# A change to a kernel

A Trainium2 kernel in raw Bass. Each change is traced through the code before it is run; then its result is given, and at the end why.

## The inputs

From the reference program:

~~~python
kernel_name = 'mk_gnn_resnorm_d2_gnn_r32_6c8cea'
~~~

The reference program's inputs, by name, type and shape:

~~~text
x: float32 [3125, 128]
src: int32 [103125]
dst: int32 [103125]
edge_attr_3: float32 [103125, 3]
edge_weight: float32 [103125]
L0_gnn_Wq: float32 [128, 128]
L0_gnn_bq: float32 [128]
L0_gnn_Wk: float32 [128, 128]
L0_gnn_bk: float32 [128]
L0_gnn_Wv: float32 [128, 128]
L0_gnn_bv: float32 [128]
L0_gnn_Wskip: float32 [128, 128]
L0_gnn_bskip: float32 [128]
L0_gnn_Wout: float32 [128, 128]
L0_gnn_bout: float32 [128]
L0_gnn_ln1_w: float32 [128]
L0_gnn_ln1_b: float32 [128]
L0_gnn_W1: float32 [512, 128]
L0_gnn_b1: float32 [512]
L0_gnn_W2: float32 [128, 512]
L0_gnn_b2: float32 [128]
L0_gnn_ln2_w: float32 [128]
L0_gnn_ln2_b: float32 [128]
L1_gnn_W_up0: float32 [32, 32]
L1_gnn_W_up1: float32 [32, 32]
L1_gnn_mlp_w0: float32 [8, 64]
L1_gnn_mlp_b0: float32 [64]
L1_gnn_mlp_w1: float32 [64, 64]
L1_gnn_mlp_b1: float32 [64]
L1_gnn_mlp_w2: float32 [64, 128]
L1_gnn_mlp_b2: float32 [128]
L1_gnn_W_out0: float32 [64, 32]
L1_gnn_W_out1: float32 [64, 32]
~~~

## The kernel

This version passes the check below. Parts that the changes do not touch are left out, as marked.

~~~python
from contextlib import ExitStack
import concourse.bass as bass
from concourse import mybir
import numpy as np
P = 128
F32 = mybir.dt.float32
BF16 = mybir.dt.bfloat16
I32 = mybir.dt.int32
U32 = mybir.dt.uint32
ALU = mybir.AluOpType
ACT = mybir.ActivationFunctionType
AX = mybir.AxisListType
ET = mybir.EngineType
N, E, D, H, C, HID = 3125, 103125, 128, 4, 32, 512
EPS = 1e-5
NB = 8
QT = 4
SLOTS = 4
BODY = QT * SLOTS
ITERS = -(-E // (P * BODY))
NT = ITERS * BODY
TC = -(-NT // P)
TPAD = TC * P
NODE_TILES = -(-(N + P) // P)
NW = NODE_TILES * P
NCH = 7
CW = -(-N // (NCH * 2)) * 2
GE = NT * P // 16
BIG = 1e38
QC = QT * P
assert NCH * CW <= NW and CW <= 512 and NT * P >= E and TPAD >= NT
K_ID, K_IOTA, K_COL, K_NEGB, K_LN, K_EPS = 0, 128, 256, 257, 258, 259
K_N = 260
V_BSKIP, V_BOUT, V_L1W, V_L1B, V_L2W, V_L2B, V_B2, V_B1, V_MB0, V_MB1 = 0, 1, 2, 3, 4, 5, 6, 7, 11, 12
V_N = 13
W_SKIP, W_OUT, W_1, W_2, W_UP, W_M1, W_M2, W_OA, W_OB, W_M0 = 0, 128, 256, 768, 1280, 1408, 1536, 1664, 1792, 1920
W_N = 2048
def build(nc, a, out):
    with ExitStack() as ctx:
        def sb(name, shape, dt=F32):
            return ctx.enter_context(nc.sbuf_tensor(name, shape, dt))
        def sem(name):
            return ctx.enter_context(nc.semaphore(name))
        def slot_sems(name, n=SLOTS):
            return [sem(f"{name}{i}") for i in range(n)]
        def dram(name, shape, dt=F32):
            return nc.dram_tensor(name, shape, dt, kind="Internal").ap()
        q_tab = dram("q_tab", [NW, D])
        kv_tab = dram("kv_tab", [NW, 2 * D])
        up_tab = dram("up_tab", [NW, D])
        v_edges = dram("v_edges", [P, NT * D])
        emb_rows = dram("emb_rows", [NB, NT * P])
        carry_in = dram("carry_in", [2 * H * TC, P])
# ... lines 54 to 59 left out
        xT = sb("xT", [P, NW])
# ... lines 61 to 67 left out
        acc = sb("acc", [P, 2, NW])
# ... lines 69 to 78 left out
        work = sb("work", [P, 2, QC])
        arena = sb("arena", [P, 4 * NW])
        small = sb("small", [P, P + 2 * H * TC])
        ones_mean = sb("ones_mean", [P, P])
# ... lines 83 to 85 left out
        ps = ctx.enter_context(nc.psum_tensor("ps", [P, 8, 512], F32))
        ident = consts[:, K_ID:K_ID + P]
        iota = consts[:, K_IOTA:K_IOTA + P]
        def vec(j, n=1):
            return vecs[:, j:j + n]
        def wt(off, n=P):
            return weights[:, off:off + n]
# ... lines 93 to 108 left out
        exb, msg0, hot_b = [arena[:, j * SLOTS * QC:(j + 1) * SLOTS * QC].rearrange("p (s t f) -> p s t f", s=SLOTS, t=QT)
                            for j in range(3)]
        R = [arena[:, j * NW:(j + 1) * NW] for j in range(4)]
        hbuf = rows[:].rearrange("p a b c -> p (a b c)")
        MA = arena[:, 0:2 * QC].rearrange("p (b t f) -> p b t f", b=2, t=QT)
        MB = arena[:, 2 * QC:4 * QC].rearrange("p (b t f) -> p b t f", b=2, t=QT)
        h1s = arena[:, 4 * QC:6 * QC].rearrange("p (b n) -> p b n", b=2)
# ... lines 116 to 133 left out
        v_in, exb_ready, hot_ready, msg_ready, sum_ready, acc_step = (
            slot_sems("v_in"), sem("exb_ready"), sem("hot_ready"), sem("msg_ready"), sem("sum_ready"), sem("acc_step"))
        acc_zero, pad_zero, b2_in = sem("acc_zero"), sem("pad_zero"), sem("b2_in")
        conv_a, conv_b, conv, skip_mm, skip_sb, out1_mm = sem("conv_a"), sem("conv_b"), sem("conv"), sem("skip_mm"), sem("skip_sb"), sem("out1_mm")
        ln_in, mean_mm, centred, squared, var_mm, std, inv, scaled, ln_out = (
            sem("ln_in"), sem("mean_mm"), sem("centred"), sem("squared"), sem("var_mm"), sem("std"), sem("inv"), sem("scaled"), sem("ln_out"))
        h_mm, h_sb, mlp_mm = sem("h_mm"), sem("h_sb"), sem("mlp_mm")
        up_mm, up_sb, up_out = sem("up_mm"), sem("up_sb"), slot_sems("up_out", 2)
# ... lines 142 to 146 left out
        square_ready, square2_ready, rel_ready, acc_step_z = sem("square_ready"), sem("square2_ready"), sem("rel_ready"), sem("acc_step_z")
        sum2_ready, acc2_step, acc2_zero = sem("sum2_ready"), sem("acc2_step"), sem("acc2_zero")
        fin_mm, fin_out = sem("fin_mm"), sem("fin_out")
        def loop(eng, body):
            body(0, True)
            with eng.Fori(1, ITERS) as i:
                body(i, False)
        def loop_ahead(eng, body):
            body(0, True, False)
            with eng.Fori(1, ITERS - 1) as i:
                body(i, False, False)
            body(ITERS - 1, False, True)
        STAGES = 8
        def stage(t):
            return rowsf[:, (t % STAGES) * 3 * D:(t % STAGES + 1) * 3 * D]
        def stages_of(b):
            return len(range(b, NODE_TILES, STAGES))
        def node_cols(j):
            return slice(j * CW, (j + 1) * CW)
        dst_flat = a["dst_flat"]
        block = ctx.enter_context(nc.Block())
        @block.sync
        def _(sp):
            sp.dma_start(wqkv[:], a["wqkv"]).then_inc(ld["x"], 16)
            sp.dma_start(bqkv[:], a["bqkv"].partition_broadcast(P)).then_inc(ld["x"], 16)
            for j in range(2):
                cs = slice(j * NW // 2, (j + 1) * NW // 2)
                sp.dma_start(xT[:, cs], a["xT"][:, cs]).then_inc(ld_x[j], 16)
            sp.dma_start(dst_i[:], a["dst_col"]).then_inc(ld["graph"], 16)
            sp.dma_start(base_i[:], a["dst_first"].partition_broadcast(P)).then_inc(ld["graph"], 16)
# ... lines 177 to 213 left out
            sp.wait_ge(c_scan, 2)
            sp.dma_start(carry_out[0:H * TC].rearrange("(h c) p -> h (c p)", h=H), rowout[:, 0, 0:TPAD]).then_inc(c_back, 16)
            sp.dma_start(carry_out[H * TC:].rearrange("(h c) p -> h (c p)", h=H), rowout[:, 1, 1:TPAD + 1]).then_inc(c_back, 16)
            sp.wait_ge(c_back, 32)
            sp.dma_start(small[0:2 * H * TC, 0:P], carry_out).then_inc(c_back, 16)
            sp.wait_ge(bprep, 6)
            for k in range(3):
                sp.dma_start(b2rows[k:k + 1, :], b2p[0:1, k, :]).then_inc(b2_in, 16)
            sp.wait_ge(back_sb, TC)
            def loads_v(i, first):
                for s in range(SLOTS):
                    if not first:
                        sp.wait_ge(msg_ready, SLOTS * i + s - SLOTS + 1)
                    sp.dma_start(rows[:, s, :, 0:D], v_edges[:, bass.ds((i * BODY + s * QT) * D, QT * D)]
                                 .rearrange("p (t f) -> p t f", t=QT)).then_inc(v_in[s], 16)
            loop(sp, loads_v)
            for t in range(NODE_TILES):
                sp.wait_ge(up_sb, t + 1)
                sp.dma_start(up_tab[t * P:(t + 1) * P, :], work[:, t % 2, 0:D]).then_inc(up_out[t % 2], 16)
            sp.wait_ge(emb_out, 16 * 16)
            def loads_e(i, first):
                for u in range(2):
                    if not first:
                        sp.wait_ge(h1_mm, 2 * i + u - 1)
                    for half in range(2):
                        sp.dma_start(embb[half * NB:(half + 1) * NB, u, :],
                                     emb_rows[:, bass.ds((i * BODY + (2 * u + half) * QT) * P, QC)]).then_inc(e_in[u], 16)
            loop(sp, loads_e)
            for j in range(NCH):
                sp.wait_ge(ln_out, 3 * NCH + j + 1)
                w = min(CW, N - j * CW)
                sp.dma_start(out[:, j * CW:j * CW + w], R[1][:, j * CW:j * CW + w]).then_inc(fin_out, 16)
            sp.wait_ge(fin_out, 16 * NCH)
        def gather_loop(pool, table, width, landed, ready, release):
            limit, zero = pool.alloc_register(f"limit_{width}"), pool.alloc_register(f"zero_{width}")
            pool.reg_mov(limit, N)
            pool.reg_mov(zero, 0)
            def body(i, first):
                for s in range(SLOTS):
                    pool.wait_ge(ready, SLOTS * i + s + 1)
                    if not first:
                        release(i, s)
                    pool.reg_add(limit, limit, zero)
                    for k in range(QT):
                        nc.gpsimd.indirect_dma_start(
                            rows[:, s, k, 0:width], None, table,
                            bass.IndirectOffsetOnAxis(idx[:, s, k:k + 1].bitcast(U32), 0),
                            bounds_check=limit).then_inc(landed[s], 16)
            loop(pool, body)
        @block.gpsimd
        def _(pool):
            for b in range(STAGES):
                pool.wait_ge(qkv_out[b], 32 * stages_of(b))
            def release_kv(i, s):
                pool.wait_ge(prod_ready, SLOTS * i + s - SLOTS + 1)
                pool.wait_ge(v_out[s], 16 * i)
            gather_loop(pool, kv_tab, 2 * D, kv_in, idx_ready, release_kv)
            def weighted(i, first):
                for s in range(SLOTS):
                    q = SLOTS * i + s
                    pool.wait_ge(exb_ready, q + 1)
                    pool.wait_ge(v_in[s], 16 * (i + 1))
                    if not first:
                        pool.wait_ge(sum_ready, QT * (q - SLOTS + 1))
                    nc.gpsimd.tensor_tensor(msg0[:, s], rows[:, s, :, 0:D], exb[:, s], ALU.mult).then_inc(msg_ready, 1)
            loop(pool, weighted)
            for b in range(2):
                pool.wait_ge(up_out[b], 16 * (NODE_TILES // 2))
            def release_up(i, s):
                pool.wait_ge(g_used, SLOTS * i + s - SLOTS + 1)
            gather_loop(pool, up_tab, D, g_in, idx2_ready, release_up)
        @block.tensor
        def _(pe):
            pe.wait_ge(ld["x"], 32)
            for t in range(NODE_TILES):
                if t % (NODE_TILES // 2) == 0:
                    pe.wait_ge(ld_x[t // (NODE_TILES // 2)], 16)
                if t >= 2:
                    pe.wait_ge(qkv_sb, t - 1)
                pe.matmul(ps[:, t % 2, 0:3 * D], xT[:, t * P:(t + 1) * P], wqkv[:], start=True, stop=True).then_inc(qkv_mm, 1)
            pe.wait_ge(qkv_sb, NODE_TILES)
            def queries(i, first):
                for s in range(SLOTS):
                    pe.wait_ge(hotT_ready, SLOTS * i + s + 1)
                    if not first:
                        pe.wait_ge(prod_ready, SLOTS * i + s - SLOTS + 1)
                    for k in range(QT):
                        mm = pe.matmul(ps[:, s, k * P:(k + 1) * P], hot[:, s % 2, k, :], qwin[:, s, k, :], start=True, stop=True)
                    mm.then_inc(qe_ready, 1)
# ... lines 303 to 320 left out
            for c in range(TC):
                if c >= 4:
                    pe.wait_ge(back_sb, c - 3)
                for h in range(H):
                    mm = pe.transpose(ps[:, c % 4, h * P:(h + 1) * P], sc_t[:, h, c * P:(c + 1) * P], ident)
                mm.then_inc(back_mm, 1)
            pe.wait_ge(back_sb, TC)
            def sums(i, first):
                for s in range(SLOTS):
# ... lines 330 to 332 left out
                    if not first:
                        pe.wait_ge(acc_step, QT * (SLOTS * (i - 1) + s + 1) + 1)
                        pe.wait_ge(acc_step_z, QT * (SLOTS * (i - 1) + s + 1) + 1)
                    for k in range(QT):
                        for m, left in enumerate((msg0, exb)):
                            mm = pe.matmul(ps[:, 2 * s + k // 2, (2 * (k % 2) + m) * P:(2 * (k % 2) + m + 1) * P],
                                           left[:, s, k, :], hot_b[:, s, k, :], start=True, stop=True)
                        mm.then_inc(sum_ready, 1)
            loop(pe, sums)
            def by_chunk(weight, x, wait, done, banks):
                for j in range(NCH):
                    wait(j)
                    pe.matmul(ps[:, banks[j % len(banks)], 0:CW], weight, x[:, node_cols(j)], start=True, stop=True).then_inc(done, 1)
            def skip_wait(j):
                if j == 0:
                    pe.wait_ge(acc_step, QT * SLOTS * ITERS + 1)
                if j >= 2:
                    pe.wait_ge(skip_sb, j - 1)
            by_chunk(wt(W_SKIP), xT, skip_wait, skip_mm, (0, 1))
            def out1_wait(j):
                pe.wait_ge(skip_sb, j + 1)
                if j >= 2:
                    pe.wait_ge(ln_in, j - 1)
            by_chunk(wt(W_OUT), R[0], out1_wait, out1_mm, (2, 3))
            def layer_norm(n):
                for j in range(NCH):
                    g = n * NCH + j
                    pe.wait_ge(ln_in, g + 1)
                    if g >= 2:
                        pe.wait_ge(centred, g - 1)
                    pe.matmul(ps[:, 4 + g % 2, 0:CW], ones_mean[:], R[1][:, node_cols(j)], start=True, stop=True).then_inc(mean_mm, 1)
                for j in range(NCH):
                    g = n * NCH + j
                    pe.wait_ge(squared, g + 1)
                    if g >= 2:
                        pe.wait_ge(std, g - 1)
                    pe.matmul(ps[:, 6 + g % 2, 0:CW], ones_mean[:], R[2][:, node_cols(j)], start=True, stop=True).then_inc(var_mm, 1)
            layer_norm(0)
            for j in range(NCH):
                pe.wait_ge(ln_out, j + 1)
                for m in range(HID // P):
                    n = j * 4 + m
                    if n >= 2:
                        pe.wait_ge(h_sb, n - 1)
                    pe.matmul(ps[:, n % 2, 0:CW], wt(W_1 + m * P), R[1][:, node_cols(j)], start=True, stop=True).then_inc(h_mm, 1)
                pe.wait_ge(h_sb, 4 * (j + 1))
                if j >= 2:
                    pe.wait_ge(ln_in, NCH + j - 1)
                for m in range(HID // P):
                    mm = pe.matmul(ps[:, 2 + j % 2, 0:CW], wt(W_2 + m * P), hbuf[:, ((j % 2) * 4 + m) * CW:((j % 2) * 4 + m + 1) * CW],
                                   start=(m == 0), stop=(m == HID // P - 1))
                mm.then_inc(mlp_mm, 1)
            layer_norm(1)
            layer_norm(2)
            pe.wait_ge(ln_out, 3 * NCH)
            for t in range(NODE_TILES):
                if t >= 2:
                    pe.wait_ge(up_sb, t - 1)
                pe.matmul(ps[:, t % 2, 0:D], xT[:, t * P:(t + 1) * P], wt(W_UP), start=True, stop=True).then_inc(up_mm, 1)
            pe.wait_ge(up_sb, NODE_TILES)
            def hidden1(i, u, n):
                pe.wait_ge(e_in[u], 32 * (i + 1))
                if not (isinstance(n, int) and n == 0):
                    pe.wait_ge(h1_sb, n)
                pe.matmul(ps[:, 0, :], weights[0:2 * NB, W_M0:W_M0 + P], embb[0:2 * NB, u, :], start=True, stop=True).then_inc(h1_mm, 1)
            def hidden2(u, n):
                pe.wait_ge(h1_sb, n + 1)
                if not (isinstance(n, int) and n == 0):
                    pe.wait_ge(h2_sb, n)
                pe.matmul(ps[:, 1, :], wt(W_M1), h1s[:, u, :], start=True, stop=True).then_inc(h2_mm, 1)
            def edge_weights(i, first, s):
                pe.wait_ge(h2_sb, 2 * i + s // 2 + 1)
# ... lines 405 to 441 left out
            for j in range(NCH):
                if j == 0:
                    pe.wait_ge(acc2_step, QT * SLOTS * ITERS + 1)
                if j >= 2:
                    pe.wait_ge(ln_in, 3 * NCH + j - 1)
                pe.matmul(ps[:, j % 2, 0:CW], wt(W_OA), acc[:, 0, node_cols(j)], start=True, stop=False)
                pe.matmul(ps[:, j % 2, 0:CW], wt(W_OB), acc[:, 1, node_cols(j)], start=False, stop=True).then_inc(fin_mm, 1)
            layer_norm(3)
        @block.scalar
        def _(act):
            def indices(i, s, ready):
                nc.scalar.copy(idx[:, s, :], src_col[:, bass.ds(i * BODY + s * QT, QT)]).then_inc(ready, 1)
            act.wait_ge(ld["src"], 16)
            for s in range(SLOTS):
# ... lines 456 to 485 left out
            for s in range(SLOTS):
                act.wait_ge(v_out[s], 16 * ITERS)
            def one_hots(i, s, n, to, squares, ready):
                for k in range(n):
                    op = nc.scalar.activation(to[:, k, :], iota, ACT.Square, bias=nrel[:, bass.ds(i * BODY + s * QT + k, 1)])
                op.then_inc(squares, 1)
                act.wait_ge(squares, SLOTS * i + s + 1)
                nc.scalar.activation(to[:, 0:n, :], to[:, 0:n, :], ACT.Relu, bias=1.0, scale=-1.0).then_inc(ready, 1)
            act.wait_ge(rel_ready, 1)
            def spread(i, first):
                for s in range(SLOTS):
                    if not first:
                        act.wait_ge(sum_ready, QT * (SLOTS * (i - 1) + s + 1))
                    nc.scalar.copy(exb[:, s].rearrange("p t (h c) -> p (t h) c", h=H),
                                   alpha[:, bass.ds(i * BODY + s * QT, QT), :].rearrange("p t h -> p (t h)").unsqueeze(2)
                                   .to_broadcast([P, QT * H, C])).then_inc(exb_ready, 1)
                    one_hots(i, s, QT - 1, hot_b[:, s], square_ready, hot_ready)
            loop(act, spread)
            def layer_norm(n):
                for j in range(NCH):
                    act.wait_ge(centred, n * NCH + j + 1)
                    nc.scalar.activation(R[2][:, node_cols(j)], R[1][:, node_cols(j)], ACT.Square).then_inc(squared, 1)
                for j in range(NCH):
                    g = n * NCH + j
                    act.wait_ge(var_mm, g + 1)
                    nc.scalar.activation(R[2][:, node_cols(j)], ps[:, 6 + g % 2, 0:CW], ACT.Sqrt,
                                         bias=consts[:, K_EPS:K_EPS + 1]).then_inc(std, 1)
            layer_norm(0)
            for j in range(NCH):
                if j >= 2:
                    act.wait_ge(mlp_mm, j - 1)
                for m in range(HID // P):
                    n = 4 * j + m
                    act.wait_ge(h_mm, n + 1)
                    nc.scalar.activation(hbuf[:, ((j % 2) * 4 + m) * CW:((j % 2) * 4 + m + 1) * CW], ps[:, n % 2, 0:CW], ACT.Relu,
                                         bias=vec(V_B1 + m)).then_inc(h_sb, 1)
            layer_norm(1)
            layer_norm(2)
            for t in range(NODE_TILES):
                act.wait_ge(up_mm, t + 1)
                if t >= 2:
                    act.wait_ge(up_out[t % 2], 16 * (t // 2))
                nc.scalar.mul(work[:, t % 2, 0:D], ps[:, t % 2, 0:D], 1.0 / np.sqrt(32).item()).then_inc(up_sb, 1)
            act.wait_ge(acc2_zero, 1)
            for s in range(SLOTS):
                indices(0, s, idx2_ready)
            def silu1(u, n):
                act.wait_ge(h1_mm, n + 1)
                if not (isinstance(n, int) and n < 2):
                    act.wait_ge(h2_mm, n - 1)
                nc.scalar.activation(h1s[:, u, :], ps[:, 0, :], ACT.Silu, bias=vec(V_MB0)).then_inc(h1_sb, 1)
            def silu2(u, n):
                act.wait_ge(h2_mm, n + 1)
                if not (isinstance(n, int) and n < 2):
                    act.wait_ge(w_mm, 2 * n - 2)
                nc.scalar.activation(h2s[:, u, :], ps[:, 1, :], ACT.Silu, bias=vec(V_MB1)).then_inc(h2_sb, 1)
            def edge_units(i, first, last):
                for u in range(2):
# ... lines 544 to 560 left out
        def _(dve):
# ... lines 562 to 578 left out
            def radius():
                dve.wait_ge(ld["r"], 16 * 16)
                v.tensor_scalar(emb_m, emb, 1.0, 1e4, ALU.is_gt, ALU.mult).then_inc(r_clip, 1)
                dve.wait_ge(r_clip, 1)
                v.tensor_scalar(emb, emb, 0.0, 1.0, ALU.max, ALU.min).then_inc(r_clip, 1)
                dve.wait_ge(r_clip, 2)
                v.tensor_tensor(emb, emb, emb_m, ALU.add).then_inc(r_clip, 1)
# ... lines 586 to 644 left out
            K = H * TC
# ... lines 646 to 698 left out
            def bases(i, s, n=QT):
                _, base = nc.values_load_multi_w_load_instructions(
                    base_i[0:1, bass.ds(i * BODY + s * QT, n)], engines=(ET.DVE,), min_val=0, max_val=N,
                    skip_runtime_bounds_check_because="destinations are node numbers")
                return base
            def add_tile(i, s, k, base, bank, ready, step):
                t = QT * (SLOTS * i + s) + k
                if k % 2 == 0:
                    dve.wait_ge(ready, t + 2)
                dve.wait_ge(step, t + 1)
                to = acc[:, :, bass.ds(base[k], P)]
                v.tensor_tensor(to, to, ps[:, bank + k // 2, (k % 2) * 256:(k % 2) * 256 + 256]
                                .rearrange("p (m f) -> p m f", m=2), ALU.add).then_inc(step, 1)
            def add_halves(i, s, k, base, bank, ready, steps):
                t = QT * (SLOTS * i + s) + k
                if k % 2 == 0:
                    dve.wait_ge(ready, t + 2)
                for m in range(2):
                    dve.wait_ge(steps[m], t + 1)
                    to = acc[:, m, bass.ds(base[k], P)]
                    v.tensor_tensor(to, to, ps[:, bank + k // 2, (2 * (k % 2) + m) * P:(2 * (k % 2) + m + 1) * P],
                                    ALU.add).then_inc(steps[m], 1)
# ... lines 721 to 725 left out
            def last_hot(t, b):
                v.tensor_scalar(hot_b[:, b, QT - 1, :], iota, rel[:, bass.ds(t, 1)], None, ALU.is_equal).then_inc(last_hot_ready, 1)
            def sum_edges(i, first, last):
                base = bases(i, 0, BODY)
# ... lines 730 to 738 left out
            loop_ahead(dve, sum_edges)
            dve.wait_ge(acc_step, QT * SLOTS * ITERS + 1)
            dve.wait_ge(acc_step_z, QT * SLOTS * ITERS + 1)
            for j in range(NCH):
                cs = node_cols(j)
                v.tensor_scalar(R[3][:, cs], acc[:, 1, cs], 1e-30, None, ALU.max).then_inc(conv_a, 1)
            for j in range(NCH):
                cs = node_cols(j)
                dve.wait_ge(conv_a, j + 1)
                v.reciprocal(R[2][:, cs], R[3][:, cs]).then_inc(conv_b, 1)
                dve.wait_ge(conv_b, j + 1)
                v.tensor_tensor(R[0][:, cs], acc[:, 0, cs], R[2][:, cs], ALU.mult).then_inc(conv, 1)
            for j in range(NCH):
                cs = node_cols(j)
                dve.wait_ge(conv, j + 1)
                dve.wait_ge(skip_mm, j + 1)
                v.scalar_tensor_tensor(out=R[0][:, cs], in0=ps[:, j % 2, 0:CW], scalar=vec(V_BSKIP), in1=R[0][:, cs],
                                       op0=ALU.add, op1=ALU.add).then_inc(skip_sb, 1)
            for j in range(NCH):
                cs = node_cols(j)
                dve.wait_ge(out1_mm, j + 1)
                v.scalar_tensor_tensor(out=R[1][:, cs], in0=ps[:, 2 + j % 2, 0:CW], scalar=vec(V_BOUT), in1=xT[:, cs],
                                       op0=ALU.add, op1=ALU.add).then_inc(ln_in, 1)
            def layer_norm(n, affine=None):
                for j in range(NCH):
                    g, cs = n * NCH + j, node_cols(j)
                    dve.wait_ge(mean_mm, g + 1)
                    v.tensor_tensor(R[1][:, cs], R[1][:, cs], ps[:, 4 + g % 2, 0:CW], ALU.subtract).then_inc(centred, 1)
                for j in range(NCH):
                    g, cs = n * NCH + j, node_cols(j)
                    dve.wait_ge(std, g + 1)
                    v.reciprocal(R[2][:, cs], R[2][:, cs]).then_inc(inv, 1)
                    dve.wait_ge(inv, g + 1)
                    op = v.tensor_tensor(R[1][:, cs], R[1][:, cs], R[2][:, cs], ALU.mult)
                    if affine is None:
                        op.then_inc(ln_out, 1)
                    else:
                        op.then_inc(scaled, 1)
                        dve.wait_ge(scaled, g + 1)
                        v.tensor_scalar(R[1][:, cs], R[1][:, cs], vec(affine), vec(affine + 1), ALU.mult, ALU.add).then_inc(ln_out, 1)
            layer_norm(0, V_L1W)
            for j in range(NCH):
                cs = node_cols(j)
                dve.wait_ge(mlp_mm, j + 1)
                v.scalar_tensor_tensor(out=R[1][:, cs], in0=ps[:, 2 + j % 2, 0:CW], scalar=vec(V_B2), in1=R[1][:, cs],
                                       op0=ALU.add, op1=ALU.add).then_inc(ln_in, 1)
            layer_norm(1, V_L2W)
            for j in range(NCH):
                cs = node_cols(j)
                dve.wait_ge(ln_out, NCH + j + 1)
                v.tensor_tensor(R[1][:, cs], R[1][:, cs], xT[:, cs], ALU.add).then_inc(ln_in, 1)
            v.memset(acc[:], 0.0).then_inc(acc2_zero, 1)
            for j in range(NCH):
                g, cs = 2 * NCH + j, node_cols(j)
                dve.wait_ge(mean_mm, g + 1)
                v.tensor_tensor(R[1][:, cs], R[1][:, cs], ps[:, 4 + g % 2, 0:CW], ALU.subtract).then_inc(centred, 1)
            for j in range(NCH):
                g, cs = 2 * NCH + j, node_cols(j)
                dve.wait_ge(std, g + 1)
                v.reciprocal(R[2][:, cs], R[2][:, cs]).then_inc(inv, 1)
                dve.wait_ge(inv, g + 1)
                v.tensor_tensor(xT[:, cs], R[1][:, cs], R[2][:, cs], ALU.mult).then_inc(ln_out, 1)
            dve.wait_ge(b2_in, 48)
            v.tensor_copy(b2rep[0:3], b2rows[0:3].unsqueeze(1).to_broadcast([3, QT, D])).then_inc(prep, 1)
            v.memset(flag[:, 1:2], 0.0).then_inc(acc2_step, 1)
            dve.wait_ge(acc2_zero, 1)
            dve.wait_ge(acc2_step, 1)
            dve.wait_ge(ln_out, 3 * NCH)
            def messages(i, first):
                for s in range(SLOTS):
                    q = SLOTS * i + s
                    b = s % 2
                    before = None if first and s == 0 else (i if s else i - 1, (s - 1) % SLOTS)
                    if before:
                        base = bases(*before)
                    def add(k):
                        if before:
                            add_tile(*before, k, base, 4 + 2 * (before[1] % 2), sum2_ready, acc2_step)
                    g = rows[:, s, :, 0:D]
                    w = ps[:, 2 + b, :].rearrange("p (t f) -> p t f", t=QT)
                    ss = g[:, :, 0:32]
                    vv = g[:, :, 32:128].rearrange("p t (c m) -> p t c m", c=3)
                    y = yvec[:, bass.ds((i * BODY + s * QT) * 3, 3 * QT)].rearrange("p (t c) -> p t c", c=3) \
                        .unsqueeze(3).to_broadcast([P, QT, 3, 32])
                    vyb = vy[:, b].rearrange("p t (c m) -> p t c m", c=3)
                    dve.wait_ge(g_in[s], 16 * QT * (i + 1))
                    v.tensor_tensor(vyb, vv, y, ALU.mult).then_inc(vy_ready, 1)
                    dve.wait_ge(w_mm, q + 1)
                    v.tensor_tensor(ub[:, b], w[:, :, 32:64], ss, ALU.mult).then_inc(u_ready, 1)
                    dve.wait_ge(vy_ready, q + 1)
                    v.tensor_tensor(tb[:, 2 * b], vyb[:, :, 0], vyb[:, :, 1], ALU.add).then_inc(t1_ready, 1)
                    add(0)
                    if not first or s >= 2:
                        dve.wait_ge(sum2_ready, QT * (q - 1))
                    v.tensor_tensor(MA[:, b, :, 0:32], w[:, :, 0:32], ss, ALU.mult)
                    dve.wait_ge(t1_ready, q + 1)
                    v.tensor_tensor(tb[:, 2 * b + 1], tb[:, 2 * b], vyb[:, :, 2], ALU.add).then_inc(t2_ready, 1)
                    add(1)
                    v.tensor_tensor(MB[:, b, :, 32:128].rearrange("p t (c m) -> p t c m", c=3),
                                    w[:, :, 64:96].unsqueeze(2).to_broadcast([P, QT, 3, 32]), vv, ALU.mult).then_inc(g_used, 1)
                    add(2)
                    dve.wait_ge(t2_ready, q + 1)
                    v.tensor_tensor(MB[:, b, :, 0:32], w[:, :, 96:128], tb[:, 2 * b + 1], ALU.mult).then_inc(w_used, 1)
                    dve.wait_ge(u_ready, q + 1)
                    v.tensor_tensor(MA[:, b, :, 32:128].rearrange("p t (c m) -> p t c m", c=3),
                                    ub[:, b].unsqueeze(2).to_broadcast([P, QT, 3, 32]), y, ALU.mult).then_inc(msgs_ready, 1)
                    add(3)
            loop(dve, messages)
# ... lines 847 to 849 left out
            for j in range(NCH):
                cs = node_cols(j)
                dve.wait_ge(fin_mm, j + 1)
                v.scalar_tensor_tensor(out=R[1][:, cs], in0=ps[:, j % 2, 0:CW], scalar=1.0 / (8.0 * 16.0), in1=xT[:, cs],
                                       op0=ALU.mult, op1=ALU.add).then_inc(ln_in, 1)
            layer_norm(3)
_SHAPES = {
# ... lines 857 to 862 left out
    def l0(n):
        return f["L0_gnn_" + n]
    def l1(n):
        return f["L1_gnn_" + n]
# ... lines 867 to 909 left out
    tiles = dst.reshape(TPAD, P)
# ... lines 911 to 914 left out
    before = np.concatenate([[-1], last[:-1]]).astype(np.int32)
    after = np.concatenate([first[1:], [-1]]).astype(np.int32)
# ... lines 917 to 926 left out
def kernel(**inputs):
# ... lines 928 to 932 left out
    for k, shape in _SHAPES.items():
        assert arrays[k].shape == shape, (k, arrays[k].shape, shape)
        aps[k] = nc.dram_tensor("in_" + k, shape, mybir.dt.from_np(arrays[k].dtype), kind="ExternalInput").ap()
    out = nc.dram_tensor("out_t", (D, N), F32, kind="ExternalOutput").ap()
# ... lines 937 to 940 left out
~~~

## The check

Each version is built for the chip and then run in the instruction-level simulator with its race detector on. The run must end, and the outputs must be finite and agree with the reference within bounds. A version can fail by a data race, a semaphore race, a deadlock, NaN or inf, wrong values, a read of memory that it has not written, or a refusal by the build. The simulator fills memory that was never written with NaN and refuses most reads of bytes that still belong to an earlier tile.

## Change 1, to the kernel above

~~~diff
--- before.py
+++ after.py
@@ -23,12 +23,13 @@
 TPAD = TC * P
 NODE_TILES = -(-(N + P) // P)
 NW = NODE_TILES * P
-NCH = 7
-CW = -(-N // (NCH * 2)) * 2
+CT = 4
+CW = CT * P
+NCH = -(-N // CW)
 GE = NT * P // 16
 BIG = 1e38
 QC = QT * P
-assert NCH * CW <= NW and CW <= 512 and NT * P >= E and TPAD >= NT
+assert CW <= 512 and NT * P >= E and TPAD >= NT
 K_ID, K_IOTA, K_COL, K_NEGB, K_LN, K_EPS = 0, 128, 256, 257, 258, 259
 K_N = 260
 V_BSKIP, V_BOUT, V_L1W, V_L1B, V_L2W, V_L2B, V_B2, V_B1, V_MB0, V_MB1 = 0, 1, 2, 3, 4, 5, 6, 7, 11, 12
@@ -109,6 +110,8 @@
         exb, msg0, hot_b = [arena[:, j * SLOTS * QC:(j + 1) * SLOTS * QC].rearrange("p (s t f) -> p s t f", s=SLOTS, t=QT)
                             for j in range(3)]
         R = [arena[:, j * NW:(j + 1) * NW] for j in range(4)]
+        den = small[:, 0:CT * NCH * H].rearrange("p (t h) -> p t h", h=H)
+        dev = small[:, CT * NCH * H:CT * NCH * (H + 1)]
         hbuf = rows[:].rearrange("p a b c -> p (a b c)")
         MA = arena[:, 0:2 * QC].rearrange("p (b t f) -> p b t f", b=2, t=QT)
         MB = arena[:, 2 * QC:4 * QC].rearrange("p (b t f) -> p b t f", b=2, t=QT)
@@ -135,6 +138,7 @@
             slot_sems("v_in"), sem("exb_ready"), sem("hot_ready"), sem("msg_ready"), sem("sum_ready"), sem("acc_step"))
         acc_zero, pad_zero, b2_in = sem("acc_zero"), sem("pad_zero"), sem("b2_in")
         conv_a, conv_b, conv, skip_mm, skip_sb, out1_mm = sem("conv_a"), sem("conv_b"), sem("conv"), sem("skip_mm"), sem("skip_sb"), sem("out1_mm")
+        den_mm, inv_mm, inv_spread = sem("den_mm"), sem("inv_mm"), sem("inv_spread")
         ln_in, mean_mm, centred, squared, var_mm, std, inv, scaled, ln_out = (
             sem("ln_in"), sem("mean_mm"), sem("centred"), sem("squared"), sem("var_mm"), sem("std"), sem("inv"), sem("scaled"), sem("ln_out"))
         h_mm, h_sb, mlp_mm = sem("h_mm"), sem("h_sb"), sem("mlp_mm")
@@ -161,8 +165,18 @@
             return rowsf[:, (t % STAGES) * 3 * D:(t % STAGES + 1) * 3 * D]
         def stages_of(b):
             return len(range(b, NODE_TILES, STAGES))
+        node_tiles = -(-N // P)
+        def chunk_tiles(j):
+            return range(CT * j, min(CT * (j + 1), node_tiles))
+        def width(j):
+            return len(chunk_tiles(j)) * P
         def node_cols(j):
-            return slice(j * CW, (j + 1) * CW)
+            return slice(j * CW, j * CW + width(j))
+        def hidden(j, m):
+            at = ((j % 2) * (HID // P) + m) * CW
+            return hbuf[:, at:at + width(j)]
+        def tile_cols(t):
+            return slice(t * P, (t + 1) * P)
         dst_flat = a["dst_flat"]
         block = ctx.enter_context(nc.Block())
         @block.sync
@@ -227,9 +241,10 @@
                     sp.dma_start(rows[:, s, :, 0:D], v_edges[:, bass.ds((i * BODY + s * QT) * D, QT * D)]
                                  .rearrange("p (t f) -> p t f", t=QT)).then_inc(v_in[s], 16)
             loop(sp, loads_v)
-            for t in range(NODE_TILES):
-                sp.wait_ge(up_sb, t + 1)
-                sp.dma_start(up_tab[t * P:(t + 1) * P, :], work[:, t % 2, 0:D]).then_inc(up_out[t % 2], 16)
+            for j in range(NCH):
+                sp.wait_ge(up_sb, j + 1)
+                sp.dma_start(up_tab[node_cols(j), :].rearrange("(t p) f -> p t f", p=P),
+                             work[:, j % 2, 0:width(j)].rearrange("p (t f) -> p t f", f=D)).then_inc(up_out[j % 2], 16)
             sp.wait_ge(emb_out, 16 * 16)
             def loads_e(i, first):
                 for u in range(2):
@@ -240,7 +255,7 @@
                                      emb_rows[:, bass.ds((i * BODY + (2 * u + half) * QT) * P, QC)]).then_inc(e_in[u], 16)
             loop(sp, loads_e)
             for j in range(NCH):
-                sp.wait_ge(ln_out, 3 * NCH + j + 1)
+                sp.wait_ge(scaled, 3 * NCH + j + 1)
                 w = min(CW, N - j * CW)
                 sp.dma_start(out[:, j * CW:j * CW + w], R[1][:, j * CW:j * CW + w]).then_inc(fin_out, 16)
             sp.wait_ge(fin_out, 16 * NCH)
@@ -277,8 +292,10 @@
                         pool.wait_ge(sum_ready, QT * (q - SLOTS + 1))
                     nc.gpsimd.tensor_tensor(msg0[:, s], rows[:, s, :, 0:D], exb[:, s], ALU.mult).then_inc(msg_ready, 1)
             loop(pool, weighted)
+            pool.wait_ge(conv, NCH)
+            nc.gpsimd.memset(acc[:], 0.0).then_inc(acc2_zero, 1)
             for b in range(2):
-                pool.wait_ge(up_out[b], 16 * (NODE_TILES // 2))
+                pool.wait_ge(up_out[b], 16 * len(range(b, NCH, 2)))
             def release_up(i, s):
                 pool.wait_ge(g_used, SLOTS * i + s - SLOTS + 1)
             gather_loop(pool, up_tab, D, g_in, idx2_ready, release_up)
@@ -339,34 +356,68 @@
                                            left[:, s, k, :], hot_b[:, s, k, :], start=True, stop=True)
                         mm.then_inc(sum_ready, 1)
             loop(pe, sums)
-            def by_chunk(weight, x, wait, done, banks):
-                for j in range(NCH):
-                    wait(j)
-                    pe.matmul(ps[:, banks[j % len(banks)], 0:CW], weight, x[:, node_cols(j)], start=True, stop=True).then_inc(done, 1)
-            def skip_wait(j):
-                if j == 0:
-                    pe.wait_ge(acc_step, QT * SLOTS * ITERS + 1)
+            pe.wait_ge(acc_step, QT * SLOTS * ITERS + 1)
+            pe.wait_ge(acc_step_z, QT * SLOTS * ITERS + 1)
+            def denominators(j):
                 if j >= 2:
-                    pe.wait_ge(skip_sb, j - 1)
-            by_chunk(wt(W_SKIP), xT, skip_wait, skip_mm, (0, 1))
-            def out1_wait(j):
-                pe.wait_ge(skip_sb, j + 1)
+                    pe.wait_ge(conv_a, j - 1)
+                for k, t in enumerate(chunk_tiles(j)):
+                    mm = pe.matmul(ps[:, 4 + j % 2, k * H:(k + 1) * H], acc[:, 1, tile_cols(t)], ident[:, 0:P:C], start=True, stop=True)
+                mm.then_inc(den_mm, 1)
+            def inverses(j):
+                pe.wait_ge(conv_b, j + 1)
                 if j >= 2:
-                    pe.wait_ge(ln_in, j - 1)
-            by_chunk(wt(W_OUT), R[0], out1_wait, out1_mm, (2, 3))
+                    pe.wait_ge(conv, j - 1)
+                for k, t in enumerate(chunk_tiles(j)):
+                    mm = pe.matmul(ps[:, 6 + j % 2, k * P:(k + 1) * P], den[:, t, :].unsqueeze(2).to_broadcast([P, H, C]),
+                                   ident, start=True, stop=True)
+                mm.then_inc(inv_mm, 1)
+            def skip(j):
+                if j >= 4:
+                    pe.wait_ge(skip_sb, j - 3)
+                pe.matmul(ps[:, j % 4, 0:width(j)], wt(W_SKIP), xT[:, node_cols(j)], start=True, stop=True).then_inc(skip_mm, 1)
+            for j in range(NCH + 2):
+                if j < NCH:
+                    denominators(j)
+                if j >= 2:
+                    inverses(j - 2)
+                if j < 4:
+                    skip(j)
+            for j in range(4, NCH):
+                skip(j)
+            for j in range(NCH):
+                pe.wait_ge(skip_sb, min(j + 5, NCH))
+                if j >= 4:
+                    pe.wait_ge(ln_in, j - 3)
+                pe.matmul(ps[:, j % 4, 0:width(j)], wt(W_OUT), R[0][:, node_cols(j)], start=True, stop=True).then_inc(out1_mm, 1)
             def layer_norm(n):
                 for j in range(NCH):
                     g = n * NCH + j
                     pe.wait_ge(ln_in, g + 1)
-                    if g >= 2:
+                    if j >= 2:
                         pe.wait_ge(centred, g - 1)
-                    pe.matmul(ps[:, 4 + g % 2, 0:CW], ones_mean[:], R[1][:, node_cols(j)], start=True, stop=True).then_inc(mean_mm, 1)
-                for j in range(NCH):
+                    pe.matmul(ps[:, 4 + j % 2, 0:width(j)], ones_mean[:], R[1][:, node_cols(j)], start=True, stop=True).then_inc(mean_mm, 1)
+                def variance(j):
                     g = n * NCH + j
                     pe.wait_ge(squared, g + 1)
-                    if g >= 2:
+                    if j >= 2:
                         pe.wait_ge(std, g - 1)
-                    pe.matmul(ps[:, 6 + g % 2, 0:CW], ones_mean[:], R[2][:, node_cols(j)], start=True, stop=True).then_inc(var_mm, 1)
+                    for k, t in enumerate(chunk_tiles(j)):
+                        mm = pe.matmul(ps[:, 2 + j % 2, k:k + 1], R[2][:, tile_cols(t)], ones_mean[:, 0:1], start=True, stop=True)
+                    mm.then_inc(var_mm, 1)
+                def to_features(j):
+                    g = n * NCH + j
+                    pe.wait_ge(inv, g + 1)
+                    if j >= 2:
+                        pe.wait_ge(scaled, g - 1)
+                    for k, t in enumerate(chunk_tiles(j)):
+                        mm = pe.matmul(ps[:, 6 + j % 2, k * P:(k + 1) * P], dev[:, t:t + 1].to_broadcast([P, P]), ident, start=True, stop=True)
+                    mm.then_inc(inv_spread, 1)
+                for j in range(NCH + 2):
+                    if j < NCH:
+                        variance(j)
+                    if j >= 2:
+                        to_features(j - 2)
             layer_norm(0)
             for j in range(NCH):
                 pe.wait_ge(ln_out, j + 1)
@@ -374,22 +425,25 @@
                     n = j * 4 + m
                     if n >= 2:
                         pe.wait_ge(h_sb, n - 1)
-                    pe.matmul(ps[:, n % 2, 0:CW], wt(W_1 + m * P), R[1][:, node_cols(j)], start=True, stop=True).then_inc(h_mm, 1)
+                    pe.matmul(ps[:, n % 2, 0:width(j)], wt(W_1 + m * P), R[1][:, node_cols(j)], start=True, stop=True).then_inc(h_mm, 1)
                 pe.wait_ge(h_sb, 4 * (j + 1))
                 if j >= 2:
                     pe.wait_ge(ln_in, NCH + j - 1)
                 for m in range(HID // P):
-                    mm = pe.matmul(ps[:, 2 + j % 2, 0:CW], wt(W_2 + m * P), hbuf[:, ((j % 2) * 4 + m) * CW:((j % 2) * 4 + m + 1) * CW],
+                    mm = pe.matmul(ps[:, 2 + j % 2, 0:width(j)], wt(W_2 + m * P), hidden(j, m),
                                    start=(m == 0), stop=(m == HID // P - 1))
                 mm.then_inc(mlp_mm, 1)
             layer_norm(1)
             layer_norm(2)
-            pe.wait_ge(ln_out, 3 * NCH)
-            for t in range(NODE_TILES):
-                if t >= 2:
-                    pe.wait_ge(up_sb, t - 1)
-                pe.matmul(ps[:, t % 2, 0:D], xT[:, t * P:(t + 1) * P], wt(W_UP), start=True, stop=True).then_inc(up_mm, 1)
-            pe.wait_ge(up_sb, NODE_TILES)
+            for j in range(NCH):
+                pe.wait_ge(scaled, 2 * NCH + j + 1)
+                if j >= 2:
+                    pe.wait_ge(up_sb, j - 1)
+                for k, t in enumerate(chunk_tiles(j)):
+                    mm = pe.matmul(ps[:, j % 2, k * P:(k + 1) * P], xT[:, tile_cols(t)], wt(W_UP), start=True, stop=True)
+                mm.then_inc(up_mm, 1)
+            pe.wait_ge(up_sb, NCH)
+            pe.wait_ge(scaled, 3 * NCH)
             def hidden1(i, u, n):
                 pe.wait_ge(e_in[u], 32 * (i + 1))
                 if not (isinstance(n, int) and n == 0):
@@ -444,8 +498,8 @@
                     pe.wait_ge(acc2_step, QT * SLOTS * ITERS + 1)
                 if j >= 2:
                     pe.wait_ge(ln_in, 3 * NCH + j - 1)
-                pe.matmul(ps[:, j % 2, 0:CW], wt(W_OA), acc[:, 0, node_cols(j)], start=True, stop=False)
-                pe.matmul(ps[:, j % 2, 0:CW], wt(W_OB), acc[:, 1, node_cols(j)], start=False, stop=True).then_inc(fin_mm, 1)
+                pe.matmul(ps[:, j % 2, 0:width(j)], wt(W_OA), acc[:, 0, node_cols(j)], start=True, stop=False)
+                pe.matmul(ps[:, j % 2, 0:width(j)], wt(W_OB), acc[:, 1, node_cols(j)], start=False, stop=True).then_inc(fin_mm, 1)
             layer_norm(3)
         @block.scalar
         def _(act):
@@ -501,31 +555,34 @@
                                    .to_broadcast([P, QT * H, C])).then_inc(exb_ready, 1)
                     one_hots(i, s, QT - 1, hot_b[:, s], square_ready, hot_ready)
             loop(act, spread)
-            def layer_norm(n):
+            def layer_norm(n, affine=None):
                 for j in range(NCH):
                     act.wait_ge(centred, n * NCH + j + 1)
                     nc.scalar.activation(R[2][:, node_cols(j)], R[1][:, node_cols(j)], ACT.Square).then_inc(squared, 1)
                 for j in range(NCH):
-                    g = n * NCH + j
-                    act.wait_ge(var_mm, g + 1)
-                    nc.scalar.activation(R[2][:, node_cols(j)], ps[:, 6 + g % 2, 0:CW], ACT.Sqrt,
+                    tiles = chunk_tiles(j)
+                    act.wait_ge(var_mm, n * NCH + j + 1)
+                    nc.scalar.activation(dev[:, tiles[0]:tiles[-1] + 1], ps[:, 2 + j % 2, 0:len(tiles)], ACT.Sqrt,
                                          bias=consts[:, K_EPS:K_EPS + 1]).then_inc(std, 1)
-            layer_norm(0)
+                if affine is not None:
+                    for j in range(NCH):
+                        act.wait_ge(scaled, n * NCH + j + 1)
+                        nc.scalar.activation(R[1][:, node_cols(j)], R[1][:, node_cols(j)], ACT.Identity, bias=vec(affine + 1)).then_inc(ln_out, 1)
+            layer_norm(0, V_L1W)
             for j in range(NCH):
                 if j >= 2:
                     act.wait_ge(mlp_mm, j - 1)
                 for m in range(HID // P):
                     n = 4 * j + m
                     act.wait_ge(h_mm, n + 1)
-                    nc.scalar.activation(hbuf[:, ((j % 2) * 4 + m) * CW:((j % 2) * 4 + m + 1) * CW], ps[:, n % 2, 0:CW], ACT.Relu,
-                                         bias=vec(V_B1 + m)).then_inc(h_sb, 1)
-            layer_norm(1)
+                    nc.scalar.activation(hidden(j, m), ps[:, n % 2, 0:width(j)], ACT.Relu, bias=vec(V_B1 + m)).then_inc(h_sb, 1)
+            layer_norm(1, V_L2W)
             layer_norm(2)
-            for t in range(NODE_TILES):
-                act.wait_ge(up_mm, t + 1)
-                if t >= 2:
-                    act.wait_ge(up_out[t % 2], 16 * (t // 2))
-                nc.scalar.mul(work[:, t % 2, 0:D], ps[:, t % 2, 0:D], 1.0 / np.sqrt(32).item()).then_inc(up_sb, 1)
+            for j in range(NCH):
+                act.wait_ge(up_mm, j + 1)
+                if j >= 2:
+                    act.wait_ge(up_out[j % 2], 16 * (j // 2))
+                nc.scalar.mul(work[:, j % 2, 0:width(j)], ps[:, j % 2, 0:width(j)], 1.0 / np.sqrt(32).item()).then_inc(up_sb, 1)
             act.wait_ge(acc2_zero, 1)
             for s in range(SLOTS):
                 indices(0, s, idx2_ready)
@@ -739,71 +796,75 @@
             loop_ahead(dve, sum_edges)
             dve.wait_ge(acc_step, QT * SLOTS * ITERS + 1)
             dve.wait_ge(acc_step_z, QT * SLOTS * ITERS + 1)
-            for j in range(NCH):
+            def invert_sums(j):
+                tiles = chunk_tiles(j)
+                d = den[:, tiles[0]:tiles[-1] + 1, :].rearrange("p t h -> p (t h)")
+                dve.wait_ge(den_mm, j + 1)
+                v.tensor_scalar(d, ps[:, 4 + j % 2, 0:len(tiles) * H], 1e-30, None, ALU.max).then_inc(conv_a, 1)
+                dve.wait_ge(conv_a, j + 1)
+                v.reciprocal(d, d).then_inc(conv_b, 1)
+            def divide(j):
                 cs = node_cols(j)
-                v.tensor_scalar(R[3][:, cs], acc[:, 1, cs], 1e-30, None, ALU.max).then_inc(conv_a, 1)
-            for j in range(NCH):
-                cs = node_cols(j)
-                dve.wait_ge(conv_a, j + 1)
-                v.reciprocal(R[2][:, cs], R[3][:, cs]).then_inc(conv_b, 1)
-                dve.wait_ge(conv_b, j + 1)
-                v.tensor_tensor(R[0][:, cs], acc[:, 0, cs], R[2][:, cs], ALU.mult).then_inc(conv, 1)
+                dve.wait_ge(inv_mm, j + 1)
+                v.tensor_tensor(R[0][:, cs], acc[:, 0, cs], ps[:, 6 + j % 2, 0:width(j)], ALU.mult).then_inc(conv, 1)
+            for j in range(NCH + 3):
+                if j < NCH:
+                    invert_sums(j)
+                if j >= 3:
+                    divide(j - 3)
             for j in range(NCH):
                 cs = node_cols(j)
                 dve.wait_ge(conv, j + 1)
                 dve.wait_ge(skip_mm, j + 1)
-                v.scalar_tensor_tensor(out=R[0][:, cs], in0=ps[:, j % 2, 0:CW], scalar=vec(V_BSKIP), in1=R[0][:, cs],
+                v.scalar_tensor_tensor(out=R[0][:, cs], in0=ps[:, j % 4, 0:width(j)], scalar=vec(V_BSKIP), in1=R[0][:, cs],
                                        op0=ALU.add, op1=ALU.add).then_inc(skip_sb, 1)
             for j in range(NCH):
                 cs = node_cols(j)
                 dve.wait_ge(out1_mm, j + 1)
-                v.scalar_tensor_tensor(out=R[1][:, cs], in0=ps[:, 2 + j % 2, 0:CW], scalar=vec(V_BOUT), in1=xT[:, cs],
+                v.scalar_tensor_tensor(out=R[1][:, cs], in0=ps[:, j % 4, 0:width(j)], scalar=vec(V_BOUT), in1=xT[:, cs],
                                        op0=ALU.add, op1=ALU.add).then_inc(ln_in, 1)
-            def layer_norm(n, affine=None):
+            def layer_norm(n, to=None, affine=None):
+                to = R[1] if to is None else to
                 for j in range(NCH):
                     g, cs = n * NCH + j, node_cols(j)
                     dve.wait_ge(mean_mm, g + 1)
-                    v.tensor_tensor(R[1][:, cs], R[1][:, cs], ps[:, 4 + g % 2, 0:CW], ALU.subtract).then_inc(centred, 1)
-                for j in range(NCH):
-                    g, cs = n * NCH + j, node_cols(j)
-                    dve.wait_ge(std, g + 1)
-                    v.reciprocal(R[2][:, cs], R[2][:, cs]).then_inc(inv, 1)
-                    dve.wait_ge(inv, g + 1)
-                    op = v.tensor_tensor(R[1][:, cs], R[1][:, cs], R[2][:, cs], ALU.mult)
+                    v.tensor_tensor(R[1][:, cs], R[1][:, cs], ps[:, 4 + j % 2, 0:width(j)], ALU.subtract).then_inc(centred, 1)
+                def invert(j):
+                    tiles = chunk_tiles(j)
+                    d = dev[:, tiles[0]:tiles[-1] + 1]
+                    dve.wait_ge(std, n * NCH + j + 1)
+                    v.reciprocal(d, d).then_inc(inv, 1)
+                def scale(j):
+                    cs, spread = node_cols(j), ps[:, 6 + j % 2, 0:width(j)]
+                    dve.wait_ge(inv_spread, n * NCH + j + 1)
                     if affine is None:
-                        op.then_inc(ln_out, 1)
+                        v.tensor_tensor(to[:, cs], R[1][:, cs], spread, ALU.mult).then_inc(scaled, 1)
                     else:
-                        op.then_inc(scaled, 1)
-                        dve.wait_ge(scaled, g + 1)
-                        v.tensor_scalar(R[1][:, cs], R[1][:, cs], vec(affine), vec(affine + 1), ALU.mult, ALU.add).then_inc(ln_out, 1)
-            layer_norm(0, V_L1W)
+                        v.scalar_tensor_tensor(out=to[:, cs], in0=R[1][:, cs], scalar=vec(affine), in1=spread,
+                                               op0=ALU.mult, op1=ALU.mult).then_inc(scaled, 1)
+                for j in range(NCH + 3):
+                    if j < NCH:
+                        invert(j)
+                    if j >= 3:
+                        scale(j - 3)
+            layer_norm(0, affine=V_L1W)
             for j in range(NCH):
                 cs = node_cols(j)
                 dve.wait_ge(mlp_mm, j + 1)
-                v.scalar_tensor_tensor(out=R[1][:, cs], in0=ps[:, 2 + j % 2, 0:CW], scalar=vec(V_B2), in1=R[1][:, cs],
+                v.scalar_tensor_tensor(out=R[1][:, cs], in0=ps[:, 2 + j % 2, 0:width(j)], scalar=vec(V_B2), in1=R[1][:, cs],
                                        op0=ALU.add, op1=ALU.add).then_inc(ln_in, 1)
-            layer_norm(1, V_L2W)
+            layer_norm(1, affine=V_L2W)
             for j in range(NCH):
                 cs = node_cols(j)
                 dve.wait_ge(ln_out, NCH + j + 1)
                 v.tensor_tensor(R[1][:, cs], R[1][:, cs], xT[:, cs], ALU.add).then_inc(ln_in, 1)
-            v.memset(acc[:], 0.0).then_inc(acc2_zero, 1)
-            for j in range(NCH):
-                g, cs = 2 * NCH + j, node_cols(j)
-                dve.wait_ge(mean_mm, g + 1)
-                v.tensor_tensor(R[1][:, cs], R[1][:, cs], ps[:, 4 + g % 2, 0:CW], ALU.subtract).then_inc(centred, 1)
-            for j in range(NCH):
-                g, cs = 2 * NCH + j, node_cols(j)
-                dve.wait_ge(std, g + 1)
-                v.reciprocal(R[2][:, cs], R[2][:, cs]).then_inc(inv, 1)
-                dve.wait_ge(inv, g + 1)
-                v.tensor_tensor(xT[:, cs], R[1][:, cs], R[2][:, cs], ALU.mult).then_inc(ln_out, 1)
+            layer_norm(2, to=xT)
             dve.wait_ge(b2_in, 48)
             v.tensor_copy(b2rep[0:3], b2rows[0:3].unsqueeze(1).to_broadcast([3, QT, D])).then_inc(prep, 1)
             v.memset(flag[:, 1:2], 0.0).then_inc(acc2_step, 1)
             dve.wait_ge(acc2_zero, 1)
             dve.wait_ge(acc2_step, 1)
-            dve.wait_ge(ln_out, 3 * NCH)
+            dve.wait_ge(scaled, 3 * NCH)
             def messages(i, first):
                 for s in range(SLOTS):
                     q = SLOTS * i + s
@@ -850,7 +911,7 @@
             for j in range(NCH):
                 cs = node_cols(j)
                 dve.wait_ge(fin_mm, j + 1)
-                v.scalar_tensor_tensor(out=R[1][:, cs], in0=ps[:, j % 2, 0:CW], scalar=1.0 / (8.0 * 16.0), in1=xT[:, cs],
+                v.scalar_tensor_tensor(out=R[1][:, cs], in0=ps[:, j % 2, 0:width(j)], scalar=1.0 / (8.0 * 16.0), in1=xT[:, cs],
                                        op0=ALU.mult, op1=ALU.add).then_inc(ln_in, 1)
             layer_norm(3)
 _SHAPES = {
~~~

### Trace

1. The hunks, in order.
   - Constants: CT=4, CW=512, NCH=ceil(3125/512)=7. The assert loses `NCH * CW <= NW`.
   - New views `den` and `dev` of `small`; new semaphores `den_mm`, `inv_mm`, `inv_spread`; helpers `chunk_tiles`, `width`, `node_cols`, `hidden`, `tile_cols`.
   - SP: `up_tab` is stored per chunk, and the output waits on `scaled`.
   - Pool: clears `acc` after `conv`; new `up_out` counts.
   - PE: denominators, inverses and skip interleaved; out1 over four banks; variance per node in banks 2,3; `to_features` in banks 6,7; MLP widths; `up` per chunk; final widths.
   - ACT: Sqrt into `dev`, Identity for the affine bias, `hidden`, `up` per chunk.
   - DVE: `invert_sums`, `divide`, a new `layer_norm`, the `acc` memset removed, waits moved to `scaled`.

2. Sizes. NODE_TILES=26, NW=3328, node_tiles=25. Chunks 0 to 5 hold four tiles (512 columns) and chunk 6 holds tile 24 (128 columns, 3072:3200). Does dropping the assert allow an overrun? The largest column is 3200, below 3328, and 512 fp32 is one 2 KiB bank. `small` is 128+2*4*7=184 wide; `den` takes 0:112 and `dev` 112:140. `hidden` ends at 7*512+512=4096. `rows` is indexed with width 2D over 4*4 pieces, so it holds at least 4096. Both fit.

3. Columns 3125:3199 are now computed. Are they written and finite? `xT` is loaded over all NW columns and matmuls already read all 26 tiles. `acc` is NW wide and adds target bases up to N; its first clear is in left-out lines. A zero sum gives max 1e-30, then 1e30, which times `acc` 0 is 0. In the spreading matmul 1e30 meets identity zeros, giving 0, so neighbouring columns stay finite.

4. Algebra of the new matmuls (lhsT.T @ rhs). Denominators: `acc[:, 1, tile]` against `ident[:, 0:P:C]` gives [node, 4], the value at feature 32h; `exb` is `alpha` broadcast over C, so 32 features share that sum. Inverses: stationary `den[:, t, :]` broadcast to (h, c) against `ident` gives out[(h c), n]=den[n, h]. Variance: squares of a tile against `ones_mean[:, 0:1]` give a per-node mean. `to_features` gives out[f, n]=dev[n]. These match the old values, and the steps are free-dimension steps on SBUF operands, so partitions still come from dim 0.

5. Several `start=True` matmuls share one bank, for instance k*P in bank 6. Does a later start harm an earlier result? The Trainium skill states that `first_mm` clears bits and not data, and each of these is a single matmul that nothing later accumulates onto. No loss.

6. Deadlock in the division pipeline. PE trip j runs `denominators(j)` (waits `conv_a` j-1), then `inverses(j-2)` (waits `conv_b` j-1 and, from j=4, `conv` j-3). DVE trip j runs `invert_sums(j)` then `divide(j-3)`. At PE j=4, `conv` 1 is `divide(0)` at DVE trip 3, after `invert_sums(3)`, which needs `den_mm` 4 from PE trip 3, already issued. At PE j=8, `conv` 5 is `divide(4)` at DVE trip 7, with no invert before it in that trip. `divide(4)` needs `inv_mm` 5 from PE trip 6. It moves.

7. Skip and out1. `skip(0..3)` use banks 0 to 3 after PE waits for the final `acc_step` and `acc_step_z`, so the adds out of those banks are over. `skip(4)` waits `skip_sb` 1; DVE reaches skip after all divides, whose matmuls PE issued earlier. out1(0) waits `skip_sb` 5, covering skip(4) in bank 0; out1(2) waits 7; out1(4) waits `ln_in` 1. Each bank is evacuated first, and R[0] columns are ready because `skip_sb` exceeds j.

8. Layer norm order. PE trip j: `variance(j)` waits `squared` and `std` j-1; `to_features(j-2)` waits `inv` j-1 and, from j=4, `scaled` j-3. DVE trip j: `invert(j)`, `scale(j-3)`. At PE j=4, `scaled` 1 is `scale(0)` at DVE trip 3, after `invert(3)`, needing `std` 4 and `var_mm` 4 from PE trip 3. ACT finishes all squares first, and those need only `centred`. At j=8, `scaled` 5 is at DVE trip 7. No cycle.

9. The guards became `j >= 2` instead of `g >= 2`. Can chunks 0 and 1 of a later norm meet an unread bank? Mean banks 4,5 and spread banks 6,7 are read by DVE before it raises the next norm's `ln_in`, on which PE waits. Variance banks 2,3: ACT's reads raise `std`, which `inv` follows, and PE waited on every `inv`. In norm 0 banks 2,3 hold out1, and PE waited all seven `ln_in`. In norm 1 they hold MLP results, evacuated by DVE with `ln_in`. In norm 3 DVE's last readers precede `ln_in` too.

10. Same-engine DVE hazards. The skill warns that back-to-back DVE read-after-write is unsafe without a semaphore. `reciprocal(d, d)` waits `conv_a`; `scale` reads the centred R[1] through `inv_spread`, behind `squared` and `centred`; the norm 2 residual waits `ln_out`, raised by ACT; `fin` reads `xT` after `scaled` 3*NCH. PSUM inputs per DVE instruction: one each.

11. Counts. `scaled` is raised by DVE 7 times per norm, 28 in all; SP waits 22 to 28. `ln_out` is now raised only by ACT in norms 0 and 1, 14 in all; printed waits are j+1 and NCH+j+1, at most 14. The old 3*NCH waits on PE and DVE are both rewritten.

12. The moved clear of `acc`. Pool waits `conv` 7. `divide(6)` follows every `acc[:, 0]` read, and it needs `inv_mm`, hence `conv_b`, hence `den_mm`, so PE's reads of `acc[:, 1]` are over. DVE waits `acc2_zero` before messages, and ACT waits for the same single increment. Pool touches SBUF only.

13. The `up` stage. ACT waits `up_out[j%2]` 16*(j//2): 16 at j=2 and 3, 32 at 4 and 5, 48 at 6, so one store per semaphore is in flight. Pool waits 64 and 48, all seven stores. Rows 0 to 3199 are written and the gather limit is N=3125, so no unwritten row is within bounds. Banks 0,1 come from the MLP, whose `h_sb` was awaited. The last `up_mm` needs `scaled` 21, so ACT's later arena writes still follow the norm 2 reads.

14. Reuse of `small` and `dev`. `small` receives `carry_out` before the sums; its readers are in left-out lines, and nothing printed reads it after `back_sb`. For `dev`, ACT's next Sqrt waits `var_mm` of the next norm, which PE issues after the earlier `to_features` reads; matmuls complete in program order by the skill.

15. Forecast: no fault emerges from the printed lines. The riskiest new access is Pool's clear of `acc` beside PE's reads of `acc[:, 1]`, closed by `pool.wait_ge(conv, NCH)` with `divide` behind `inv_mm`. What remains is the left-out use of `small` and whether the builder takes the broadcast stationary operands. A pass is expected.

Verdict before the run: it passes the check (chance of passing: 82 in 100).

### Result

The version was refused by the build.

~~~text
AssertionError: matmul: the stationary operand (lhsT) lowers to [[184, 128], [1, 4], [0, 32]], which must be a [K, M] pattern with exactly one free dimension (got 3 dims including the partition dim); slice or rearrange lhsT so its free dims merge (the compiler back end: "RHS AP can only have one free dimension")
  line 998, in kernel: build(nc, aps, out)
  line 302, in build: @block.tensor
  line 383, in _: inverses(j - 2)
  line 372, in inverses: mm = pe.matmul(ps[:, 6 + j % 2, k * P:(k + 1) * P], den[:, t, :].unsqueeze(2).to_broadcast([P, H, C]),
~~~

## Trying a fix

The message refuses the `lhsT` of the matmul in `inverses`. In `[[184, 128], [1, 4], [0, 32]]`, 184 is the row of `small` and 128 its partitions; 4 is H at step 1, and 32 is C at step 0. The change's `den[:, t, :].unsqueeze(2).to_broadcast([P, H, C])` repeats each head separately, so the steps 1 and 0 cannot merge into the one free dimension that a stationary operand may have.

A repair must store the 128 repeated values per node beforehand. The reciprocal on DVE can do it: it reads `d` broadcast over C and writes `R[2][:, node_cols(j)]`, which stays unused until the squares. `inverses` then reads a plain tile, still behind `conv_b`. The other broadcast stationary, `dev[:, t:t + 1].to_broadcast([P, P])`, has a single free dimension and stays.

~~~diff
--- before.py
+++ after.py
@@ -370,6 +370,5 @@
                     pe.wait_ge(conv, j - 1)
                 for k, t in enumerate(chunk_tiles(j)):
-                    mm = pe.matmul(ps[:, 6 + j % 2, k * P:(k + 1) * P], den[:, t, :].unsqueeze(2).to_broadcast([P, H, C]),
-                                   ident, start=True, stop=True)
+                    mm = pe.matmul(ps[:, 6 + j % 2, k * P:(k + 1) * P], R[2][:, tile_cols(t)], ident, start=True, stop=True)
                 mm.then_inc(inv_mm, 1)
             def skip(j):
@@ -803,5 +802,6 @@
                 v.tensor_scalar(d, ps[:, 4 + j % 2, 0:len(tiles) * H], 1e-30, None, ALU.max).then_inc(conv_a, 1)
                 dve.wait_ge(conv_a, j + 1)
-                v.reciprocal(d, d).then_inc(conv_b, 1)
+                v.reciprocal(R[2][:, node_cols(j)].rearrange("p (a c) -> p a c", c=C),
+                             d.unsqueeze(2).to_broadcast([P, len(tiles) * H, C])).then_inc(conv_b, 1)
             def divide(j):
                 cs = node_cols(j)
~~~

The stationary operand is now 128 adjacent columns, one free dimension, with head h at columns 32h to 32h+31. `conv_b` still orders the write before PE's read, and the first square into `R[2]` follows every divide, hence `inv_mm`. `R[2]` ends at column 3200 of 3328, as the squares already do. What remains is a left-out alias of the arena, or a second refusal, likeliest at the broadcast `dev`. A pass is expected. Chance of passing: 80 in 100.

The patched version passed the check.

The run confirms that the build takes the plain `R[2]` tile and that `dev[:, t:t + 1].to_broadcast([P, P])` is accepted as it stands; the patched version was not run on a chip. The patch cures the fault. It gives up part of the change: the reciprocal again covers 128 values per node instead of H. A DVE copy after the small reciprocal, with a semaphore between, could have kept that. The sentence "A repair must store the 128 repeated values per node beforehand" is too strong: `den[:, t, h:h + 1].to_broadcast([P, C])` has one free dimension, as the accepted `dev` broadcast has, so one matmul per head into 32 output partitions would need no stored copy. That form was not run.

## Why change 1 failed

The deciding rule is stated by the message: lhsT must be a [K, M] pattern with exactly one free dimension. Two free dimensions of more than one element each merge only where the outer step equals the span of the inner one, and a span of step 0 is 0. Before the change the division used no matmul: DVE clamped `acc[:, 1, cs]` into `R[3][:, cs]` and took the reciprocal of that at full width, and the matmuls beside it took plain column slices such as `wt(W_SKIP)` as stationary operands.

On a chip. The build refuses this version, so no program exists and nothing reaches a chip.

The trace in hindsight. Step 4 stopped short of the deciding rule. It checked the algebra of "stationary `den[:, t, :]` broadcast to (h, c)" and closed legality with "free-dimension steps on SBUF operands, so partitions still come from dim 0". That settles the partition rule only; how many free dimensions a stationary operand may have was assumed. Step 15 named "whether the builder takes the broadcast stationary operands" as open and still forecast a pass, which proved false.

The shape was printed, and writing out the pairs of `to_broadcast([P, H, C])` would have shown two free dimensions where every older stationary operand in the printed lines has one.

To carry over. When a change feeds a matmul a broadcast or rearranged view as its stationary operand, write out the [step, count] pairs and check that the free dimensions merge into one; correct algebra does not settle that.
